# A change to a kernel

A Trainium2 kernel in Tile. Each change is traced through the code before it is run; then its result is given, and at the end why.

## The inputs

The reference program's inputs, by name, type and shape:

~~~text
L0_attn_x: float32 [8, 512, 256]
L0_attn_conv_w: float32 [256, 1, 3]
L0_attn_maa_x: float32 [256]
L0_attn_maa_w: float32 [256]
L0_attn_maa_k: float32 [256]
L0_attn_maa_v: float32 [256]
L0_attn_maa_r: float32 [256]
L0_attn_maa_g: float32 [256]
L0_attn_maa_w1: float32 [256, 160]
L0_attn_maa_w2: float32 [5, 32, 256]
L0_attn_time_decay: float32 [256]
L0_attn_decay_w1: float32 [256, 64]
L0_attn_decay_w2: float32 [64, 256]
L0_attn_Wr: float32 [256, 256]
L0_attn_Wk: float32 [256, 256]
L0_attn_Wv: float32 [256, 256]
L0_attn_Wg: float32 [256, 256]
L0_attn_Wo: float32 [256, 256]
L0_attn_ln_w: float32 [256]
L0_attn_ln_b: float32 [256]
L0_attn_gate_w: float32 [256, 256]
L0_attn_gate_b: float32 [256]
L0_ffn_Wg: float32 [8, 256]
L0_ffn_W1: float32 [8, 704, 256]
L0_ffn_W2: float32 [8, 704, 256]
L0_ffn_W3: float32 [8, 256, 704]
L1_attn_norm1_w: float32 [256]
L1_attn_norm2_w: float32 [256]
L1_attn_g_wq: float32 [256, 256]
L1_attn_g_kv_down: float32 [256, 64]
L1_attn_g_k_up: float32 [64, 64]
L1_attn_g_v_up: float32 [64, 64]
L1_attn_g_wo: float32 [256, 256]
L1_attn_l_wq: float32 [256, 256]
L1_attn_l_wk: float32 [256, 64]
L1_attn_l_wv: float32 [256, 64]
L1_attn_l_wo: float32 [256, 256]
L1_ffn_router_w: float32 [16, 256]
L1_ffn_correction_bias: float32 [16]
L1_ffn_gate_w: float32 [16, 256, 64]
L1_ffn_up_w: float32 [16, 256, 64]
L1_ffn_down_w: float32 [16, 64, 256]
L1_ffn_shared_gate_w: float32 [512, 256]
L1_ffn_shared_up_w: float32 [512, 256]
L1_ffn_shared_down_w: float32 [256, 512]
~~~

## The kernel

This version passes the check below. Parts that the changes do not touch are left out, as marked.

~~~python
from contextlib import ExitStack
import numpy as np
import concourse.bass as bass
import concourse.tile as tile
from concourse import mybir
from concourse._compat import with_exitstack
F32 = mybir.dt.float32
I32 = mybir.dt.int32
AF = mybir.ActivationFunctionType
ALU = mybir.AluOpType
AX = mybir.AxisListType
PSUM = bass.MemoryType.PSUM
DRAM = bass.MemoryType.DRAM
P = 128
B, T, D = 8, 512, 256
NC = D // P
NT = T // P
H = 16
HD = 16
PAD = 2
E0, H0 = 8, 704
NJ0 = H0 // P
CH = 256
NS = CH // P
TOP0 = 2
NCH = B * T * TOP0 // CH + E0 - 1
NSLOT = NCH * CH
NTT = B * NT
GU0 = (2 * NJ0 + 1) * NC * P
DN0 = (NJ0 + 1) * D
# ... lines 31 to 37 left out
VECS = (
    "conv0", "conv1", "conv2", "maa_x", "maa_w", "maa_k", "maa_v", "maa_r", "maa_g",
    "time_decay", "ln_w", "ln_b", "gate_b", "norm1_w", "norm2_w",
)
VEC = {n: i for i, n in enumerate(VECS)}
_C = {}
_at = 0
for _n, _w in (
    ("ident", P), ("take", 32 + 24), ("mean", P), ("center", P), ("tri8", E0 * E0),
    ("before", P), ("fresh", E0 * NTT), ("full", T * B // CH), ("chunk", NCH), ("part", 1),
    ("tri16", E1 * E1), ("tri4", G1 * G1), ("causal", P), ("band", P + WIN),
    ("cos_g", NT * HD), ("sin_g", NT * HD), ("cos_l", NT * HD), ("sin_l", NT * HD),
# ... lines 50 to 54 left out
def constants():
# ... lines 56 to 58 left out
    def put(name, a):
        lo, hi = _C[name]
        out[:, lo:hi] = np.broadcast_to(np.asarray(a, f).reshape(-1, hi - lo), (P, hi - lo))
    put("ident", p == q)
    put("take", np.arange(32 + 24)[None, :] == 24 + p // HD)
    block = (p % 8 == q % 8).astype(f) / HD
    put("mean", block)
    put("center", (p == q).astype(f) - block)
# ... lines 67 to 69 left out
    put("fresh", np.arange(E0 * NTT)[None, :] % NTT != 0)
    put("full", np.arange(T * B // CH)[None, :] * CH)
    put("chunk", np.arange(NCH)[None, :])
# ... lines 73 to 76 left out
    for s, base in (("g", 1000000.0), ("l", 10000.0)):
        inv = f(1.0) / f(base) ** (np.arange(0, HD, 2, dtype=f) / f(HD))
        ang = np.arange(T, dtype=f)[:, None] * inv[None, :]
        cos = np.repeat(np.cos(ang), 2, axis=1)
        sin = np.stack([-np.sin(ang), np.sin(ang)], axis=-1).reshape(T, HD)
        for name, a in ((f"cos_{s}", cos), (f"sin_{s}", sin)):
            put(name, a.reshape(NT, P, HD).transpose(1, 0, 2).reshape(P, NT * HD))
    pick = (np.arange(E1)[:, None] == np.arange(E1 * H1)[None, :] // H1).astype(f)
    return out, pick
def by_value():
    row = np.arange(D)
    c, g, s, hh = row // P, row % P // 32, row % 32 // 8, row % 8
    return c * P + hh * HD + 4 * s + g
def bc(ap, axis, n):
    shape = list(ap.shape)
    shape.insert(axis, n)
# ... lines 93 to 106 stand in the diff
    vec_e, act_e, pool_e, pe = nc.vector, nc.scalar, nc.gpsimd, nc.tensor
    const = ctx.enter_context(tc.tile_pool(name="const", bufs=1))
    stream = ctx.enter_context(tc.tile_pool(name="stream", bufs=1, space=DRAM))
    small = ctx.enter_context(tc.tile_pool(name="small", bufs=2))
    cst = const.tile([P, FIRST_L1], F32, name="cst")
    act_e.dma_start(cst, a["cst"][:, :FIRST_L1])
    C = {n: cst[:, lo:hi] for n, (lo, hi) in _C.items() if hi <= FIRST_L1}
    ident = C["ident"]
    vecs = const.tile([P, len(VECS), NC], F32, name="vecs")
    act_e.dma_start(vecs, a["vecs"])
    wg0 = const.tile([P, NC, E0], F32, name="wg0")
    act_e.dma_start(wg0, a["wg0"])
    def V(name, c):
        return vecs[:, VEC[name], c : c + 1]
# ... lines 121 to 123 left out
    after = [stream.tile([T, D], F32, name=f"after{b}", tag=f"after{b}") for b in range(B)]
    outs = stream.tile([NSLOT, D], F32, name="outs")
    slot = [const.tile([P, NTT], I32, name=f"slot{i}", tag=f"slot{i}") for i in range(2)]
    wslot = [const.tile([P, NTT], F32, name=f"wslot{i}", tag=f"wslot{i}") for i in range(2)]
    mhalf = const.tile([P, NT * (H + KVH)], F32, name="mhalf")
    pool_e.memset(mhalf, -0.5)
    geps = const.tile([P, 1], F32, name="geps")
    vec_e.memset(geps, 1e-05 * 8.0**2)
    def rsqrt(o, x, n):
        pool_e.tensor_tensor(o, x, mhalf[:, :n], ALU.pow)
    def layer_norm(dst, src, tag):
# ... lines 135 to 140 left out
        vec_e.tensor_scalar(rs, mv[:, :, 1], 1e-05, None, ALU.add)
# ... lines 142 to 146 left out
    def chosen(dst, s, n, k, tri, tmp, tag, tags=None):
        rows = s.shape[1]
        tags = tags or (f"gt{n}", f"eq{n}")
        gt = tmp.tile([P, rows, n, n], F32, tag=tags[0], name=f"gt{n}_{tag}", bufs=1)
        eq = tmp.tile([P, rows, n, n], F32, tag=tags[1], name=f"eq{n}_{tag}", bufs=1)
        other, own = bc(s, 2, n), bc(s, 3, n)
        vec_e.tensor_tensor(gt, other, own, ALU.is_gt)
        vec_e.tensor_tensor(eq, other, own, ALU.is_equal)
        vec_e.tensor_tensor(
            eq.rearrange("p r i j -> p r (i j)"), eq.rearrange("p r i j -> p r (i j)"),
            bc(tri, 1, rows), ALU.mult,
        )
        vec_e.tensor_tensor(gt, gt, eq, ALU.add)
        vec_e.tensor_reduce(dst, gt, AX.X, ALU.add)
        vec_e.tensor_scalar(dst, dst, float(k), None, ALU.is_lt)
    def hidden_tile(xT, w, pool, hpool, tag):
        g = pool.tile([P, T], F32, tag="gu", name=f"g_{tag}")
        for c in range(NC):
            pe.matmul(g, w[:, 0, c * P : (c + 1) * P], xT[c], start=c == 0, stop=c == NC - 1)
        u = pool.tile([P, T], F32, tag="gu", name=f"u_{tag}")
        for c in range(NC):
            pe.matmul(u, w[:, 1, c * P : (c + 1) * P], xT[c], start=c == 0, stop=c == NC - 1)
        h = hpool.tile([P, T], F32, tag="h", name=f"h_{tag}")
        act_e.activation(h, g, AF.Silu)
# ... lines 171 to 185 stand in the diff
        m1w = keep.tile([P, NC, 160], F32, name="m1w")
        act_e.dma_start(m1w, a["maa_w1"])
        m2a = keep.tile([P, D], F32, name="m2a")
        act_e.dma_start(m2a, a["maa_w2"][0:P])
        m2b = keep.tile([96, D], F32, name="m2b")
        act_e.dma_start(m2b[64:, :], a["maa_w2"][P : P + 32])
        dw1 = keep.tile([P, NC, 64], F32, name="dw1")
        act_e.dma_start(dw1, a["decay_w1"])
        dw2 = keep.tile([64, D], F32, name="dw2")
        act_e.dma_start(dw2, a["decay_w2"])
        score = keep.tile([P, NTT, E0], F32, name="score")
        pick0 = keep.tile([P, NTT, E0], F32, name="pick0")
        slots = dram.tile([NSLOT, D], F32, name="slots", bufs=1)
        lines = [dram.tile([D, T], F32, name=f"xnT{b}", tag=f"xnT{b}", bufs=1) for b in range(B)]
        xns = [ex.tile([P, NT, D], F32, name=f"xn{b}", tag=f"xn{b}", bufs=1) for b in range(B)]
        def clear_slots():
            zero = rw.tile([P, D], F32, tag="t5a", name="zero")
            vec_e.memset(zero, 0.0)
            n = NSLOT // P
# ... lines 205 to 230 stand in the diff
            yield
        wrow = keep.tile([P, NCH], I32, name="wrow")
        def place():
            def tmp(shape, name, tag=None):
                return rw.tile(shape, F32, tag=tag or name, name=name, bufs=2 if tag == "gn" else 1)
            def flat(x):
                return x.rearrange("p t e -> p (t e)")
# ... lines 238 to 244 stand in the diff
            vec_e.tensor_copy(cnt, ps[:, 1, :].rearrange("p (t e) -> p e t", e=E0))
            vec_e.tensor_tensor_scan(
                out=flat(upto), data0=C["fresh"], data1=flat(cnt), initial=0.0,
                op0=ALU.mult, op1=ALU.add,
            )
            nf = T * B // CH
            over = tmp([P, E0, nf], "over", "gn")
            vec_e.tensor_tensor(over, bc(upto[:, :, NTT - 1], 2, nf), bc(C["full"], 1, E0), ALU.is_gt)
            ch, chto = tmp([P, E0], "ch"), tmp([P, E0], "chto")
            vec_e.tensor_reduce(ch, over, AX.X, ALU.add)
            vec_e.tensor_tensor_scan(
                out=chto, data0=one[:, :E0], data1=ch, initial=0.0, op0=ALU.mult, op1=ALU.add
            )
            past = tmp([P, NCH, E0], "past", "x")
            vec_e.tensor_tensor(past, bc(C["chunk"], 2, E0), bc(chto, 1, NCH), ALU.is_ge)
            own = tmp([P, NCH], "own")
            vec_e.tensor_reduce(own, past, AX.X, ALU.add)
            vec_e.tensor_scalar(own, own, float(E0 - 1), float(P), ALU.min, ALU.mult)
            vec_e.tensor_scalar(own, own, C["part"], None, ALU.add)
            vec_e.tensor_copy(wrow, own)
            vec_e.tensor_tensor(chto, chto, ch, ALU.subtract)
            vec_e.tensor_scalar(chto, chto, float(CH), None, ALU.mult)
            vec_e.tensor_tensor(upto, upto, cnt, ALU.subtract)
            vec_e.tensor_tensor(upto, upto, bc(chto, 2, NTT), ALU.add)
            pos = tmp([P, NTT, E0], "pos", "gn")
            vec_e.tensor_tensor(
                pos, ps[:, 0, :].rearrange("p (t e) -> p t e", e=E0),
                upto.rearrange("p e t -> p t e"), ALU.add,
            )
            at, low, high = tmp([P, NTT, E0], "at", "gt8"), tmp([P, NTT], "low"), tmp([P, NTT], "high")
            vec_e.tensor_scalar(at, pos, -1.0, float(NSLOT), ALU.mult, ALU.add)
            vec_e.tensor_tensor(at, at, pick0, ALU.mult)
            vec_e.tensor_reduce(low, at, AX.X, ALU.max)
            vec_e.tensor_scalar(low, low, -1.0, float(NSLOT), ALU.mult, ALU.add)
            vec_e.tensor_copy(slot[0], low)
            vec_e.tensor_tensor(at, pos, pick0, ALU.mult)
            vec_e.tensor_reduce(high, at, AX.X, ALU.max)
            vec_e.tensor_copy(slot[1], high)
            vec_e.tensor_tensor(at, pos, bc(high, 2, E0), ALU.is_equal)
            vec_e.tensor_tensor(at, at, pick0, ALU.mult)
            vec_e.tensor_tensor(pos, pick0, at, ALU.subtract)
# ... lines 286 to 356 stand in the diff
            pool_e.memset(xnT[:, :, 0:PAD], 0.0)
            pool_e.memset(xnT[:, :, PAD + T :], 0.0)
            nc.sync.dma_start(
# ... lines 360 to 365 stand in the diff
                return rw.tile([P, NC, T], F32, tag=tag, name=f"{tag}_{b}", bufs=bufs)
            def bank(name):
                return ps_rw.tile([P, T], F32, tag="rw", name=f"{name}_{b}")
            def project(w, xs, co, name):
                ps = bank(name)
                for c in range(NC):
                    pe.matmul(
                        ps, wmix[:, w, c, co * P : (co + 1) * P], xs[c],
                        start=c == 0, stop=c == NC - 1,
                    )
                return ps
            dx = big("dx", 1)
            for c in range(NC):
                o = dx[:, c, :]
# ... lines 380 to 392 stand in the diff
                vec_e.scalar_tensor_tensor(t, dxs[c], V("maa_x", c), xT[c], ALU.mult, ALU.add)
                xxx.append(t)
# ... lines 395 to 411 stand in the diff
                    if f < 4:
                        rows = slice(32 * f, 32 * f + 32)
# ... lines 414 to 560 stand in the diff
        hpool = l1.enter_context(tc.tile_pool(name="h1", bufs=8))
        ps_gu = l1.enter_context(tc.tile_pool(name="ps_gu1", bufs=2, space=PSUM))
        ps_sc = l1.enter_context(tc.tile_pool(name="ps_sc", bufs=4, space=PSUM))
        ps_o = l1.enter_context(tc.tile_pool(name="ps_o", bufs=1, space=PSUM))
        ps_m = l1.enter_context(tc.tile_pool(name="ps_m", bufs=1, space=PSUM))
        cst1 = keep.tile([P, NCONST - FIRST_L1], F32, name="cst1")
        act_e.dma_start(cst1, a["cst"][:, FIRST_L1:])
        for n, (lo, hi) in _C.items():
            if lo >= FIRST_L1:
                C[n] = cst1[:, lo - FIRST_L1 : hi - FIRST_L1]
        gq = keep.tile([P, NC, D], F32, name="gq")
        act_e.dma_start(gq, a["g_wq"])
        gdown = keep.tile([P, NC, 64], F32, name="gdown")
# ... lines 574 to 592 left out
        pool_e.memset(kpad, 0.0)
        def bank(name):
            return ps_m.tile([P, T], F32, tag="m", name=name)
        def transposed(src, name, outs):
            for c in range(NC):
                ps = bank(f"{name}{c}")
# ... lines 599 to 602 left out
                outs(c, ps)
        def rms_scale(x, name):
            sq = at.tile([P, NT, D], F32, tag="t2", name=f"sq_{name}")
            act_e.activation(sq, x, AF.Square)
            rs = small.tile([P, NT], F32, tag="rms", name=f"rms_{name}")
            vec_e.tensor_reduce(rs, sq, AX.X, ALU.add)
            vec_e.tensor_scalar(rs, rs, 1.0 / D, 1e-06, ALU.mult, ALU.add)
            rsqrt(rs, rs, NT)
            return rs
        def attention(x, xT, rs, window, name):
            NH = H + KVH
            qk = at.tile([P, NT, NH * HD], F32, tag="qk", name=f"qk_{name}")
            va = at.tile([P, NT, KVH, 32], F32, tag="va", name=f"va_{name}")
            pool_e.memset(va[:, :, :, HD : HD + 1], 1.0)
            pool_e.memset(va[:, :, :, HD + 1 :], 0.0)
            if not window:
                latT = at.tile([64, T], F32, tag="latT", name=f"latT_{name}")
                ps = bank(f"lat_{name}")
                for c in range(NC):
                    pe.matmul(
                        ps[:64, :], gdown[:, c, :], xT[:, c, :], start=c == 0, stop=c == NC - 1
                    )
                act_e.copy(latT, ps[:64, :])
            for t in range(NT):
                ps = bank(f"qkv{t}_{name}")
                cols = slice(t * P, (t + 1) * P)
                wq = lqkv if window else gq
                n = D + P if window else D
                for c in range(NC):
                    pe.matmul(
                        ps[:, :n], xT[:, c, cols], wq[:, c, :], start=c == 0, stop=c == NC - 1
# ... lines 634 to 637 left out
                act_e.activation(qk[:, t, :], ps[:, : NH * HD], AF.Copy, scale=sc)
                act_e.activation(
                    va[:, t, :, :HD],
                    ps[:, NH * HD : D + P].rearrange("p (h d) -> p h d", d=HD), AF.Copy, scale=sc,
                )
            s = "l" if window else "g"
            cos = C[f"cos_{s}"].rearrange("p (n d) -> p n d", d=HD)
            sin = C[f"sin_{s}"].rearrange("p (n d) -> p n d", d=HD)
            qk4 = qk.rearrange("p n (h d) -> p n h d", d=HD)
            t1 = at.tile([P, NT, NH, HD], F32, tag="t1", name=f"t1_{name}")
            t2 = at.tile([P, NT, NH, HD], F32, tag="t2", name=f"t2_{name}")
            vec_e.tensor_tensor(t1, qk4, bc(cos, 2, NH), ALU.mult)
            for i in range(2):
                vec_e.tensor_tensor(
                    t2[:, :, :, i::2], qk4[:, :, :, 1 - i :: 2], bc(sin[:, :, i::2], 2, NH),
                    ALU.mult,
                )
            vec_e.tensor_tensor(t1, t1, t2, ALU.add)
            sq = at.tile([P, NT, NH, HD], F32, tag="t2", name=f"sqk_{name}")
            act_e.activation(sq, t1, AF.Square)
            rn = at.tile([P, NT, NH], F32, tag="rn", name=f"rn_{name}")
            vec_e.tensor_reduce(rn, sq, AX.X, ALU.add)
            vec_e.tensor_scalar(rn, rn, 1.0 / HD, 1e-06, ALU.mult, ALU.add)
# ... lines 661 to 663 left out
            vec_e.tensor_tensor(
                qn.rearrange("p n (h d) -> p n h d", d=HD), t1[:, :, :H, :],
                bc(rn[:, :, :H], 3, HD), ALU.mult,
            )
            for odd in range(2):
                view = kpad[:, :, odd, :].rearrange("p n (k w) -> p n k w", w=4 * HD)
                for rep in range(2):
                    at0 = rep * 2 * HD + odd * HD
                    vec_e.tensor_tensor(
                        view[:, :, :, at0 : at0 + HD], t1[:, :, H:, :], bc(rn[:, :, H:], 3, HD),
# ... lines 674 to 676 left out
            transposed(qn, f"qT_{name}", lambda c, ps: act_e.copy(qT[:, c, :], ps))
            kT = []
            for odd in range(2):
                kt = at.tile([P, NC, T], F32, tag=f"kT{odd}", name=f"kT{odd}_{name}", bufs=2)
                transposed(
                    kpad[:, :, odd, :], f"kT{odd}_{name}",
                    lambda c, ps, kt=kt: vec_e.tensor_copy(kt[:, c, :], ps),
                )
                kT.append(kt)
# ... lines 686 to 689 left out
            mask = C["band" if window else "causal"]
            for c in range(NC):
                for odd in range(2):
                    o = ps_o.tile([P, T], F32, tag="o", name=f"o{c}{odd}_{name}")
                    for kts in units:
                        tag = f"{c}{odd}{kts[0]}_{name}"
# ... lines 696 to 702 left out
                        for kt, n, a0 in zip(kts, ns, ats):
                            q0 = kt * P
                            for i in range(4):
                                rows = slice(32 * i, 32 * i + 32)
                                pe.matmul(
                                    scs[i][:, a0 : a0 + n], kT[odd][rows, c, q0 : q0 + P],
                                    qT[rows, c, q0 : q0 + n], start=a0 == 0,
                                    stop=True, skip_group_check=True,
                                )
                        for i in range(4):
                            act_e.activation(pt[:, i, :end], scs[i][:, :end], AF.Exp, scale=0.25)
                        if window:
                            for n, a0 in zip(ns, ats):
                                vec_e.tensor_tensor(
                                    pt[:, :, a0 : a0 + n], pt[:, :, a0 : a0 + n],
                                    bc(mask[:, :n], 1, 4), ALU.mult,
                                )
                        else:
                            for a0 in ats:
                                vec_e.tensor_tensor(
                                    pt[:, :, a0 : a0 + P], pt[:, :, a0 : a0 + P], bc(mask, 1, 4),
                                    ALU.mult,
                                )
                        for kt, n, a0 in zip(kts, ns, ats):
# ... lines 727 to 734 left out
                    oT = at.tile([P, T], F32, tag="latT", name=f"oT{c}{odd}_{name}")
                    act_e.copy(oT, o)
                    ps = bank(f"oq{c}{odd}_{name}")
# ... lines 738 to 740 left out
                    rec = small.tile([P, NT, 4], F32, tag="rec", name=f"rec{c}{odd}_{name}")
                    vec_e.reciprocal(rec, oq[:, :, :, HD])
                    vec_e.tensor_tensor(
                        att6[:, :, c, :, odd, :], bc(rec, 3, HD), oq[:, :, :, :HD], ALU.mult
                    )
            attT = at.tile([P, NC, T], F32, tag="qn", name=f"attT_{name}")
            transposed(att, f"attT_{name}", lambda c, ps: act_e.copy(attT[:, c, :], ps))
            wo = lo_w if window else go
            for t in range(NT):
                ps = bank(f"wo{t}_{name}")
# ... lines 751 to 755 left out
                vec_e.tensor_tensor(x[:, t, :], x[:, t, :], ps[:, :D], ALU.add)
        def route(b, xT):
            ps = bank(f"lg_{b}")
            for t in range(NT):
                for c in range(NC):
                    pe.matmul(
                        ps[:, t * E1 : (t + 1) * E1], xT[:, c, t * P : (t + 1) * P], rtw[:, c, :],
                        start=c == 0, stop=c == NC - 1,
                    )
            def rt(n, tag):
                return at.tile([P, NT, n], F32, tag=tag, name=f"{tag}_{b}")
            s, sb, sel = rt(E1, "rs"), rt(E1, "rsb"), rt(E1, "rsel")
            gsel, gs = rt(G1, "rg"), rt(G1, "rgs")
            act_e.activation(s.rearrange("p n e -> p (n e)"), ps[:, : NT * E1], AF.Sigmoid)
            vec_e.tensor_tensor(sb, s, bc(cbias, 1, NT), ALU.add)
            def groups(x):
                return x.rearrange("p n (g e) -> p (n g) e", g=G1)
            chosen(groups(sel), groups(sb), E1 // G1, 2, C["tri4"], at, f"g{b}")
# ... lines 774 to 793 left out
        def ffn(b, xT, cT, acc):
            xs = [xT[:, c, :] for c in range(NC)]
            hs = []
            for j in range(NF1):
                h = hidden_tile(xs, w1[j], ps_gu, hpool, f"1_{b}_{j}")
                if j < NR1:
                    ps = ps_gu.tile([P, T], F32, tag="gu", name=f"cb_{b}_{j}")
# ... lines 801 to 803 left out
                if j % 6 == 5:
                    lo = j - 5
                    for t in range(NT):
                        y = ps_gu.tile([P, T], F32, tag="gu", name=f"y1_{b}_{j}_{t}")[:, :D]
# ... lines 808 to 813 left out
        def after_layer0(b):
            acc = at.tile([P, NT, D], F32, tag="acc", name=f"acc{b}", bufs=2)
            nc.sync.dma_start(acc, tokens(after[b]))
            for t in range(NT):
                n = b * NT + t
                for i in range(2):
                    y = at.tile([P, D], F32, tag="y0", name=f"y0_{n}_{i}", bufs=4)
                    pool_e.indirect_dma_start(
                        out=y, out_offset=None, in_=outs,
                        in_offset=bass.IndirectOffsetOnAxis(ap=slot[i][:, n : n + 1], axis=0),
# ... lines 824 to 828 left out
        for b in range(B):
# ... lines 830 to 833 left out
            xT = at.tile([P, NC, T], F32, tag="xT", name=f"xT_{b}", bufs=2)
            xg = at.tile([P, NC, T], F32, tag="xg", name=f"xg_{b}")
            def both(c, ps, xT=xT, xg=xg):
# ... lines 837 to 853 left out
def layouts(i):
    def rows(w):
        return np.ascontiguousarray(w.reshape(NC, P, -1).transpose(1, 0, 2))
    def hidden(gate, up, down):
        n = down.shape[0] // P
        cut = [w.reshape(NC, P, n, P).transpose(2, 1, 0, 3).reshape(n, P, D) for w in (gate, up)]
        return np.stack([*cut, down.reshape(n, P, D)], axis=2)
    def experts(gate, up, down):
        def cut(w, lo, hi):
            return w[:, lo:hi].reshape(E0, hi - lo, NC, P).transpose(0, 3, 2, 1)
        parts = []
        for j in range(NJ0):
            for w in (gate, up):
                parts.append(cut(w, j * P, (j + 1) * P).reshape(E0, P, D))
        half = [cut(w, NJ0 * P, H0) for w in (gate, up)]
        parts.append(np.concatenate(half, axis=3).reshape(E0, P, D))
        d = np.zeros((E0, NJ0 + 1, P, D), np.float32)
        dT = down.transpose(0, 2, 1)
        d[:, :NJ0] = dT[:, : NJ0 * P].reshape(E0, NJ0, P, D)
        d[:, NJ0, 64:] = dT[:, NJ0 * P :]
        dn = d.transpose(0, 2, 1, 3).reshape(E0 * P, DN0)
        return np.concatenate(parts, axis=2).reshape(E0 * P, GU0), dn
# ... lines 876 to 888 left out
    gu, dn = experts(f0["W1"], f0["W2"], f0["W3"])
# ... lines 890 to 938 left out
~~~

## The check

Each version is built for the chip and then run in the instruction-level simulator with its race detector on. The run must end, and the outputs must be finite and agree with the reference within bounds. A version can fail by a data race, a semaphore race, a deadlock, NaN or inf, wrong values, a read of memory that it has not written, or a refusal by the build. The simulator fills memory that was never written with NaN and refuses most reads of bytes that still belong to an earlier tile. Tile gives a tile its slot at its first write; tiles of one tag take their slots in the order in which the code first writes them, while other ready work may be reordered; a deadlock over slots is found when the kernel is built.

## Change 1, to the kernel above

~~~diff
--- before.py
+++ after.py
@@ -93,14 +93,18 @@
     return ap.unsqueeze(axis).to_broadcast(shape)
 def tokens(x):
     return x.rearrange("(n p) d -> p n d", p=P)
-def weave(lead, n, *sides):
-    for i in range(n):
-        next(lead, None)
-        for gen, m in sides:
-            for _ in range(m * (i + 1) // n - m * i // n):
-                next(gen, None)
-    for _ in lead:
-        pass
+class Turns:
+    def __init__(self):
+        self.running = []
+    def add(self, *gens):
+        self.running += gens
+    def turn(self):
+        for gen in list(self.running):
+            if next(gen, self) is self:
+                self.running.remove(gen)
+    def finish(self):
+        while self.running:
+            self.turn()
 @with_exitstack
 def two_layers(ctx: ExitStack, tc: tile.TileContext, a: dict, out: bass.AP):
     nc = tc.nc
@@ -171,15 +175,16 @@
         vec_e.tensor_tensor(h, h, u, ALU.mult)
         return h
     with ExitStack() as l0:
+        l0.enter_context(tc.manual_schedule())
         keep = l0.enter_context(tc.tile_pool(name="keep0", bufs=1))
         rw = l0.enter_context(tc.tile_pool(name="rw", bufs=1))
         ew = l0.enter_context(tc.tile_pool(name="ew", bufs=2))
-        hpool = l0.enter_context(tc.tile_pool(name="h0", bufs=5))
+        hpool = l0.enter_context(tc.tile_pool(name="h0", bufs=4))
         ex = l0.enter_context(tc.tile_pool(name="ex", bufs=2))
         dram = l0.enter_context(tc.tile_pool(name="dram", bufs=2, space=DRAM))
-        ps_gu = l0.enter_context(tc.tile_pool(name="ps_gu", bufs=3, space=PSUM))
-        ps_y = l0.enter_context(tc.tile_pool(name="ps_y", bufs=2, space=PSUM))
+        ps_gu = l0.enter_context(tc.tile_pool(name="ps_gu", bufs=4, space=PSUM))
         ps_rw = l0.enter_context(tc.tile_pool(name="ps_rw", bufs=2, space=PSUM))
+        ps_e = l0.enter_context(tc.tile_pool(name="ps_e", bufs=1, space=PSUM))
         ps_s = l0.enter_context(tc.tile_pool(name="ps_s", bufs=1, space=PSUM))
         wmix = keep.tile([P, 6, NC, D], F32, name="wmix")
         act_e.dma_start(wmix, a["wmix"])
@@ -205,26 +210,28 @@
             nc.sync.dma_start(slots.rearrange("(p n) d -> p n d", p=P), bc(zero, 1, n))
         def norm_and_route(b):
             xn = xns[b]
-            nc.sync.dma_start(xn, tokens(a["x"][b]))
             layer_norm(xn, xn, f"a{b}")
-            t = rw.tile([P, NC, T], F32, tag="z", name=f"xT_{b}")
-            xT = [t[:, c, :] for c in range(NC)]
+            yield
+            xT = []
             for c in range(NC):
-                ps = ps_rw.tile([P, T], F32, tag="rw", name=f"xt_{b}_{c}")
+                ps = ps_gu.tile([P, T], F32, tag="gu", name=f"xt_{b}_{c}")
                 for t in range(NT):
                     pe.transpose(
                         ps[:, t * P : (t + 1) * P], xn[:, t, c * P : (c + 1) * P], ident
                     )
-                act_e.copy(xT[c], ps)
-                nc.sync.dma_start(lines[b][c * P : (c + 1) * P], xT[c])
-            yield
-            ps = ps_y.tile([P, T], F32, tag="y", name=f"sc_{b}")
+                t = rw.tile([P, T], F32, tag="kv", name=f"xT_{b}_{c}", bufs=3)
+                act_e.copy(t, ps)
+                nc.sync.dma_start(lines[b][c * P : (c + 1) * P], t)
+                xT.append(t)
+            yield
+            ps = ps_rw.tile([P, T], F32, tag="rw", name=f"sc_{b}")
             for t in range(NT):
                 for c in range(NC):
                     pe.matmul(
                         ps[:, t * E0 : (t + 1) * E0], xT[c][:, t * P : (t + 1) * P], wg0[:, c, :],
                         start=c == 0, stop=c == NC - 1,
                     )
+            yield
             s = score[:, b * NT : (b + 1) * NT, :]
             vec_e.tensor_copy(s.rearrange("p n e -> p (n e)"), ps[:, : NT * E0])
             chosen(pick0[:, b * NT : (b + 1) * NT, :], s, E0, TOP0, C["tri8"], rw, f"a{b}")
@@ -238,7 +245,7 @@
             n = NTT * E0
             one = tmp([P, P], "one", "gn")
             vec_e.memset(one, 1.0)
-            ps = ps_y.tile([P, 2, n], F32, tag="y", name="ranks")
+            ps = ps_gu.tile([P, 2, n], F32, tag="gu", name="ranks")
             pe.matmul(ps[:, 0, :], C["before"], flat(pick0), start=True, stop=True)
             pe.matmul(ps[:, 1, :], one, flat(pick0), start=True, stop=True)
             cnt, upto = tmp([P, E0, NTT], "cnt", "gt8"), tmp([P, E0, NTT], "upto", "eq8")
@@ -286,71 +293,97 @@
             for w, of in zip(wslot, (pos, at)):
                 vec_e.tensor_tensor(of, of, score, ALU.mult)
                 vec_e.tensor_reduce(w, of, AX.X, ALU.add)
-        def scatter(b):
-            for t in range(NT):
+        def scatter():
+            for n in range(NTT):
                 for i in range(2):
-                    at = slot[i][:, b * NT + t : b * NT + t + 1]
                     pool_e.indirect_dma_start(
-                        out=slots, out_offset=bass.IndirectOffsetOnAxis(ap=at, axis=0),
-                        in_=xns[b][:, t, :], in_offset=None,
-                    )
-        def expert_chunk(i):
-            w = ew.tile([P, GU0], F32, tag="wgu", name=f"wgu_{i}", bufs=2)
-            wd = ew.tile([P, DN0], F32, tag="wdn", name=f"wdn_{i}", bufs=1)
-            for to, of in ((w, a["w0_gu"]), (wd, a["w0_dn"])):
-                pool_e.indirect_dma_start(
-                    out=to, out_offset=None, in_=of,
-                    in_offset=bass.IndirectOffsetOnAxis(ap=wrow[:, i : i + 1], axis=0),
-                )
-            yield
-            rows = slice(i * CH, (i + 1) * CH)
-            xs = ex.tile([P, NS, D], F32, tag="xs", name=f"xs_{i}", bufs=3)
-            nc.sync.dma_start(xs, slots[rows].rearrange("(n p) d -> p n d", p=P))
-            ps = ps_y.tile([P, NC, CH], F32, tag="y", name=f"xsT_{i}")
+                        out=slots,
+                        out_offset=bass.IndirectOffsetOnAxis(ap=slot[i][:, n : n + 1], axis=0),
+                        in_=xns[n // NT][:, n % NT, :], in_offset=None,
+                    )
+                yield
+        def weights(i, name, of, n, bufs):
+            w = ew.tile([P, n], F32, tag=name, name=f"{name}_{i}", bufs=bufs)
+            pool_e.indirect_dma_start(
+                out=w, out_offset=None, in_=of,
+                in_offset=bass.IndirectOffsetOnAxis(ap=wrow[:, i : i + 1], axis=0),
+            )
+            return w
+        def load_slots(i):
+            xs = ex.tile([P, NS, D], F32, tag="xs", name=f"xs_{i}", bufs=2)
+            nc.sync.dma_start(
+                xs, slots[i * CH : (i + 1) * CH].rearrange("(n p) d -> p n d", p=P)
+            )
+            return xs
+        def turned(i, xs):
+            ps = ps_gu.tile([P, NC, CH], F32, tag="gu", name=f"xsT_{i}")
             for c in range(NC):
                 for n in range(NS):
                     pe.transpose(
                         ps[:, c, n * P : (n + 1) * P], xs[:, n, c * P : (c + 1) * P], ident
                     )
-            xT = ex.tile([P, NC, CH], F32, tag="xT", name=f"xsT_{i}")
-            act_e.copy(xT, ps)
-            def hidden(o, at):
-                for c in range(NC):
-                    pe.matmul(
-                        o, w[:, at + c * P : at + (c + 1) * P], xT[:, c, :],
-                        start=c == 0, stop=c == NC - 1,
-                    )
-            hs = []
-            for j in range(0, NJ0 + 1, 2):
-                g = ps_gu.tile([P, 2, CH], F32, tag="gu", name=f"g_{i}_{j}")
-                u = ps_gu.tile([P, 2, CH], F32, tag="gu", name=f"u_{i}_{j}")
-                h = hpool.tile([P, 2, CH], F32, tag="h", name=f"h_{i}_{j}")
-                whole = min(2, NJ0 - j)
-                for k in range(whole):
-                    hidden(g[:, k, :], 2 * (j + k) * D)
-                if whole == 1:
-                    hidden(g[:, 1, :], 2 * NJ0 * D)
-                for k in range(whole):
-                    hidden(u[:, k, :], (2 * (j + k) + 1) * D)
-                act_e.activation(h[:, :whole, :], g[:, :whole, :], AF.Silu)
-                vec_e.tensor_tensor(h[:, :whole, :], h[:, :whole, :], u[:, :whole, :], ALU.mult)
-                if whole == 1:
-                    act_e.activation(h[64:, 1, :], g[:64, 1, :], AF.Silu)
-                    vec_e.tensor_tensor(h[64:, 1, :], h[64:, 1, :], g[64:, 1, :], ALU.mult)
-                hs += [h[:, 0, :], h[:, 1, :]]
-                yield
-            y = ps_y.tile([P, NS, D], F32, tag="y", name=f"y_{i}")
-            for n in range(NS):
-                for j in range(NJ0 + 1):
-                    lo = 64 * (j == NJ0)
-                    pe.matmul(
-                        y[:, n, :], hs[j][lo:, n * P : (n + 1) * P],
-                        wd[lo:, j * D : (j + 1) * D], start=j == 0, stop=j == NJ0,
-                    )
-            ys = ex.tile([P, NS, D], F32, tag="xs", name=f"ys_{i}", bufs=3)
-            act_e.copy(ys, y)
-            nc.sync.dma_start(outs[rows].rearrange("(n p) d -> p n d", p=P), ys)
-            yield
+            return ps
+        def experts():
+            nxt = weights(0, "wgu", a["w0_gu"], GU0, 2)
+            ps = turned(0, load_slots(0))
+            yield
+            for i in range(NCH):
+                w, xps = nxt, ps
+                wd = weights(i, "wdn", a["w0_dn"], DN0, 1)
+                xT = ex.tile([P, NC, CH], F32, tag="xT", name=f"xsT_{i}", bufs=1)
+                act_e.copy(xT, xps)
+                if i + 1 < NCH:
+                    nxt = weights(i + 1, "wgu", a["w0_gu"], GU0, 2)
+                    xs = load_slots(i + 1)
+                yield
+                def hidden(o, at):
+                    for c in range(NC):
+                        pe.matmul(
+                            o, w[:, at + c * P : at + (c + 1) * P], xT[:, c, :],
+                            start=c == 0, stop=c == NC - 1,
+                        )
+                hs = [hpool.tile([P, 2, CH], F32, tag="h", name=f"h_{i}_{j}") for j in range(3)]
+                def product(j, g, u):
+                    n = 2 - j // 2
+                    vec_e.tensor_tensor(hs[j][:, :n, :], hs[j][:, :n, :], u[:, :n, :], ALU.mult)
+                    if n == 1:
+                        o = hs[j][64:, 1, :]
+                        vec_e.tensor_tensor(o, o, g[64:, 1, :], ALU.mult)
+                last = None
+                for j in range(3):
+                    g = ps_gu.tile([P, 2, CH], F32, tag="gu", name=f"g_{i}_{j}")
+                    hidden(g[:, 0, :], 4 * j * D)
+                    hidden(g[:, 1, :], (4 * j + 2) * D)
+                    if last:
+                        product(j - 1, *last)
+                    yield
+                    u = ps_gu.tile([P, 2, CH], F32, tag="gu", name=f"u_{i}_{j}")
+                    n = 2 - j // 2
+                    for k in range(n):
+                        hidden(u[:, k, :], (4 * j + 2 * k + 1) * D)
+                    act_e.activation(hs[j][:, :n, :], g[:, :n, :], AF.Silu)
+                    if n == 1:
+                        act_e.activation(hs[j][64:, 1, :], g[:64, 1, :], AF.Silu)
+                    last = g, u
+                    yield
+                product(2, *last)
+                if i + 1 < NCH:
+                    ps = turned(i + 1, xs)
+                yield
+                y = ps_gu.tile([P, NS, D], F32, tag="gu", name=f"y_{i}")
+                for n in range(NS):
+                    for j in range(NJ0 + 1):
+                        lo = 64 * (j == NJ0)
+                        pe.matmul(
+                            y[:, n, :], hs[j // 2][lo:, j % 2, n * P : (n + 1) * P],
+                            wd[lo:, j * D : (j + 1) * D], start=j == 0, stop=j == NJ0,
+                        )
+                    yield
+                ys = ex.tile([P, NS, D], F32, tag="ys", name=f"ys_{i}", bufs=1)
+                act_e.copy(ys, y)
+                nc.sync.dma_start(
+                    outs[i * CH : (i + 1) * CH].rearrange("(n p) d -> p n d", p=P), ys
+                )
         made = {}
         def projections(b):
             xnT = rw.tile([P, NC, T + 2 * PAD], F32, tag="xnT", name=f"xnT_{b}")
@@ -360,6 +393,8 @@
                 xnT[:, :, PAD : PAD + T], lines[b].rearrange("(c p) t -> p c t", p=P)
             )
             xT = [xnT[:, c, PAD : PAD + T] for c in range(NC)]
+            for _ in range(3):
+                yield
             def shifted(c, s):
                 return xnT[:, c, PAD + s : PAD + s + T]
             def big(tag, bufs=2):
@@ -380,13 +415,13 @@
                 vec_e.tensor_scalar(o, xT[c], V("conv1", c), None, ALU.mult)
                 vec_e.scalar_tensor_tensor(o, shifted(c, -1), V("conv0", c), o, ALU.mult, ALU.add)
                 vec_e.scalar_tensor_tensor(o, shifted(c, 1), V("conv2", c), o, ALU.mult, ALU.add)
+                yield
             dxs = [dx[:, c, :] for c in range(NC)]
-            yield
             sig = big("sig")
+            pss = [project(5, dxs, co, f"gate{co}") for co in range(NC)]
+            yield
             for co in range(NC):
-                ps = project(5, dxs, co, f"gate{co}")
-                act_e.activation(sig[:, co, :], ps, AF.Sigmoid, bias=V("gate_b", co))
-            yield
+                act_e.activation(sig[:, co, :], pss[co], AF.Sigmoid, bias=V("gate_b", co))
             xxx = []
             for c in range(NC):
                 t = rw.tile([P, T], F32, tag="xf", name=f"xxx{c}_{b}", bufs=4)
@@ -395,17 +430,23 @@
             t5a = rw.tile([P, T], F32, tag="t5a", name=f"t5a_{b}")
             th = rw.tile([96, T], F32, tag="th", name=f"th_{b}")
             t5b = th[64:, :]
-            for t5, lo, r0, r1 in ((t5a, 0, 0, P), (t5b, P, 64, 96)):
+            yield
+            both = ((t5a, 0, 0, P), (t5b, P, 64, 96))
+            pss = []
+            for _, lo, r0, r1 in both:
                 ps = bank(f"t5{lo}")
                 for c in range(NC):
                     pe.matmul(
                         ps[r0:r1, :], m1w[:, c, lo : lo + r1 - r0], xxx[c],
                         start=c == 0, stop=c == NC - 1,
                     )
+                pss.append(ps)
+            yield
+            for (t5, _, r0, r1), ps in zip(both, pss):
                 act_e.activation(t5, ps[r0:r1, :], AF.Tanh)
             yield
             def mixed(f, name):
-                xs = []
+                pss, xs = [], []
                 for c in range(NC):
                     ps = bank(f"m{f}{c}")
                     cols = slice(c * P, (c + 1) * P)
@@ -414,147 +455,191 @@
                         pe.matmul(ps, m2a[rows, cols], t5a[rows, :], start=True, stop=True)
                     else:
                         pe.matmul(ps, m2b[64:, cols], t5b, start=True, stop=True)
+                    pss.append(ps)
+                yield
+                for c in range(NC):
                     t = rw.tile([P, T], F32, tag="xf", name=f"xf{f}{c}_{b}", bufs=4)
-                    vec_e.scalar_tensor_tensor(t, ps, V(name, c), dxs[c], ALU.add, ALU.mult)
+                    vec_e.scalar_tensor_tensor(t, pss[c], V(name, c), dxs[c], ALU.add, ALU.mult)
                     pool_e.tensor_tensor(t, t, xT[c], ALU.add)
                     xs.append(t)
+                yield
+                yield
                 return xs
-            v = big("v")
-            xs = mixed(2, "maa_v")
-            yield
+            def projected(f, w, name, tag):
+                xs = yield from mixed(f, f"maa_{name}")
+                pss = [project(w, xs, co, f"{name}{co}") for co in range(NC)]
+                yield
+                return big(tag), pss
+            v, pss = yield from projected(2, 2, "v", "v")
             for co in range(NC):
-                act_e.copy(v[:, co, :], project(2, xs, co, f"v{co}"))
+                act_e.copy(v[:, co, :], pss[co])
             vd = dram.tile([D, T], F32, tag="vd", name=f"vd_{b}")
             nc.sync.dma_start(vd.rearrange("(c p) t -> p c t", p=P), v)
             yield
-            k = big("k")
-            xs = mixed(1, "maa_k")
-            yield
+            k, pss = yield from projected(1, 1, "k", "k")
             for co in range(NC):
-                act_e.mul(k[:, co, :], project(1, xs, co, f"k{co}"), -1.0)
+                act_e.mul(k[:, co, :], pss[co], -1.0)
             yield
             d = rw.tile([P, NC, T + 1], F32, tag="d", name=f"d_{b}", bufs=2)
             pool_e.memset(d[:, :, T:], 0.0)
             dT = d[:, :, :T]
-            xs = mixed(0, "maa_w")
-            yield
+            xs = yield from mixed(0, "maa_w")
             ps = bank("dw")
             for c in range(NC):
                 pe.matmul(ps[:64, :], dw1[:, c, :], xs[c], start=c == 0, stop=c == NC - 1)
+            yield
             act_e.activation(th[:64, :], ps[:64, :], AF.Tanh)
+            yield
+            pss = []
             for co in range(NC):
-                ps = bank(f"w{co}")
-                pe.matmul(ps, dw2[:, co * P : (co + 1) * P], th[:64, :], start=True, stop=True)
-                act_e.activation(dT[:, co, :], ps, AF.Exp, bias=V("time_decay", co))
+                pss.append(bank(f"w{co}"))
+                pe.matmul(
+                    pss[co], dw2[:, co * P : (co + 1) * P], th[:64, :], start=True, stop=True
+                )
+            yield
+            for co in range(NC):
+                act_e.activation(dT[:, co, :], pss[co], AF.Exp, bias=V("time_decay", co))
             act_e.activation(dT, dT, AF.Exp, scale=-1.0)
             yield
             q = rw.tile([P, NC, T + 1], F32, tag="v", name=f"q_{b}", bufs=2)
             vec_e.tensor_scalar(q, d, 1.0, -1e-12, ALU.subtract, ALU.min)
             vec_e.scalar_tensor_tensor(q, d, 1.0, q, ALU.add, ALU.mult)
+            yield
             dq = big("dq")
             for c in range(NC):
                 vec_e.reciprocal(dq[:, c, :], q[:, c, :T])
                 yield
             vec_e.tensor_tensor(dq, dq, q[:, :, 1:], ALU.mult)
             vec_e.tensor_tensor(dq, dq, dT, ALU.mult)
+            yield
             vec_e.tensor_tensor(k, k, q[:, :, 1:], ALU.mult)
             yield
-            r = big("r")
-            xs = mixed(3, "maa_r")
-            yield
+            r, pss = yield from projected(3, 0, "r", "r")
             for co in range(NC):
-                act_e.copy(r[:, co, :], project(0, xs, co, f"r{co}"))
-            yield
-            g = big("g")
-            xs = mixed(4, "maa_g")
-            yield
+                act_e.copy(r[:, co, :], pss[co])
+            yield
+            g, pss = yield from projected(4, 3, "g", "g")
             for co in range(NC):
-                act_e.activation(g[:, co, :], project(3, xs, co, f"g{co}"), AF.Silu)
+                act_e.activation(g[:, co, :], pss[co], AF.Silu)
             made[b] = vd, sig, k, d, dq, r, g
-            yield
-        def scans(b):
-            vd, sig, k, d, dq, r, g = made.pop(b)
-            def bank(name):
-                return ps_rw.tile([P, T], F32, tag="rw", name=f"{name}_{b}")
-            x = rw.tile([P, NT, D], F32, tag="x", name=f"x_{b}")
-            nc.sync.dma_start(x, tokens(a["x"][b]))
-            NV = 2
-            z = rw.tile([P, NC, T], F32, tag="z", name=f"z_{b}")
-            for c in range(NC):
-                y = ps_s.tile([P, T], F32, tag="ys", name=f"ys{c}_{b}")
+        NV = 2
+        STEPS = P // (P // HD) // NV
+        def spread(b, c, vg):
+            kv = rw.tile([P, NV, T], F32, tag="kv", name=f"kv{c}{vg}_{b}", bufs=3)
+            for hh in range(P // HD):
+                row = c * P + hh * HD + vg * NV
+                nc.sync.dma_start(
+                    kv[hh * HD : (hh + 1) * HD], bc(made[b][0][row : row + NV, :], 0, HD)
+                )
+            return kv
+        def scans(turns):
+            todo = [(b, c, vg) for b in range(B) for c in range(NC) for vg in range(STEPS)]
+            kvs = {todo[0]: spread(*todo[0])}
+            sums = None
+            for n, (b, c, vg) in enumerate(todo):
+                if c == vg == 0:
+                    x = rw.tile([P, NT, D], F32, tag="x", name=f"x_{b}")
+                    z = rw.tile([P, NC, T], F32, tag="z", name=f"z_{b}")
+                    if b + 1 < B:
+                        turns.add(projections(b + 1))
+                _, _, k, d, dq, r, _ = made[b]
                 dc, qc, kc, rc = d[:, c, 1:], dq[:, c, :], k[:, c, :], r[:, c, :]
-                for vg in range(HD // NV):
-                    kv = rw.tile([P, NV, T], F32, tag="kv", name=f"kv{c}{vg}_{b}", bufs=3)
-                    for hh in range(P // HD):
-                        row = c * P + hh * HD + vg * NV
-                        nc.sync.dma_start(
-                            kv[hh * HD : (hh + 1) * HD],
-                            bc(vd[row : row + NV, :], 0, HD),
-                        )
-                    vec_e.tensor_tensor(kv, kv, bc(kc, 1, NV), ALU.mult)
-                    for i in range(NV):
-                        vec_e.tensor_tensor_scan(
-                            out=kv[:, i, :], data0=qc, data1=kv[:, i, :], initial=0.0,
-                            op0=ALU.mult, op1=ALU.add,
-                        )
-                        vec_e.tensor_tensor_scan(
-                            out=kv[:, i, ::-1], data0=dc[:, ::-1], data1=kv[:, i, ::-1],
-                            initial=0.0, op0=ALU.mult, op1=ALU.add,
-                        )
-                    vec_e.tensor_tensor(kv, kv, bc(rc, 1, NV), ALU.mult)
+                kv = kvs.pop((b, c, vg))
+                vec_e.tensor_tensor(kv, kv, bc(kc, 1, NV), ALU.mult)
+                if sums:
+                    sums()
+                if vg == 0:
+                    y = ps_s.tile([P, T], F32, tag="ys", name=f"ys{c}_{b}")
+                if n + 1 < len(todo) and (todo[n + 1][0] in made):
+                    kvs[todo[n + 1]] = spread(*todo[n + 1])
+                yield
+                for i in range(NV):
+                    vec_e.tensor_tensor_scan(
+                        out=kv[:, i, :], data0=qc, data1=kv[:, i, :], initial=0.0,
+                        op0=ALU.mult, op1=ALU.add,
+                    )
+                    vec_e.tensor_tensor_scan(
+                        out=kv[:, i, ::-1], data0=dc[:, ::-1], data1=kv[:, i, ::-1],
+                        initial=0.0, op0=ALU.mult, op1=ALU.add,
+                    )
+                    yield
+                vec_e.tensor_tensor(kv, kv, bc(rc, 1, NV), ALU.mult)
+                def sums(b=b, c=c, vg=vg, kv=kv, y=y, z=z, x=x):
                     for i in range(NV):
                         r0, at = (vg * NV + i) % 4 * 32, (vg * NV + i) // 4
                         pe.matmul(
                             y[r0 : r0 + 32, :], C["take"][:, 24 - 8 * at : 56 - 8 * at],
                             kv[:, i, :], start=at == 0, stop=at == 3, skip_group_check=True,
                         )
-                    yield
-                yg = rw.tile([P, T], F32, tag="gn", name=f"yg{c}_{b}", bufs=2)
-                vec_e.tensor_tensor(yg, sig[:, c, :], y, ALU.mult)
-                yc = bank(f"yc{c}")
-                pe.matmul(yc, C["center"], yg, start=True, stop=True)
-                sq = rw.tile([P, T], F32, tag="gn", name=f"sq{c}_{b}", bufs=2)
-                act_e.activation(sq, yc, AF.Square)
-                var = bank(f"var{c}")
-                pe.matmul(var, C["mean"], sq, start=True, stop=True)
-                sd = rw.tile([P, T], F32, tag="gn", name=f"sd{c}_{b}", bufs=2)
-                act_e.activation(sd, var, AF.Sqrt, bias=geps)
-                vec_e.reciprocal(sd, sd)
-                zc = z[:, c, :]
-                vec_e.tensor_tensor(zc, sd, yc, ALU.mult)
-                vec_e.tensor_scalar(zc, zc, V("ln_w", c), V("ln_b", c), ALU.mult, ALU.add)
-                pool_e.tensor_tensor(zc, zc, g[:, c, :], ALU.mult)
-            for t in range(NT):
-                ps = bank(f"o{t}")
-                for c in range(NC):
-                    pe.matmul(
-                        ps[:, :D], z[:, c, t * P : (t + 1) * P], wmix[:, 4, c, :],
-                        start=c == 0, stop=c == NC - 1,
-                    )
-                vec_e.tensor_tensor(x[:, t, :], x[:, t, :], ps[:, :D], ALU.add)
+                    if vg == STEPS - 1:
+                        turns.add(ending(b, c, y, z, x))
+                yield
+            sums()
+        def ending(b, c, y, z, x):
+            _, sig, _, _, _, _, g = made[b]
+            if c == 0:
+                nc.sync.dma_start(x, tokens(a["x"][b]))
+            yg = rw.tile([P, T], F32, tag="gn", name=f"yg{c}_{b}", bufs=2)
+            vec_e.tensor_tensor(yg, sig[:, c, :], y, ALU.mult)
+            yield
+            yc = ps_e.tile([P, T], F32, tag="e", name=f"yc{c}_{b}")
+            pe.matmul(yc, C["center"], yg, start=True, stop=True)
+            yield
+            sq = rw.tile([P, T], F32, tag="gn", name=f"sq{c}_{b}", bufs=2)
+            act_e.activation(sq, yc, AF.Square)
+            yield
+            var = ps_rw.tile([P, T], F32, tag="rw", name=f"var{c}_{b}")
+            pe.matmul(var, C["mean"], sq, start=True, stop=True)
+            yield
+            sd = rw.tile([P, T], F32, tag="gn", name=f"sd{c}_{b}", bufs=2)
+            act_e.activation(sd, var, AF.Sqrt, bias=geps)
+            yield
+            vec_e.reciprocal(sd, sd)
+            yield
+            zc = z[:, c, :]
+            vec_e.tensor_tensor(zc, sd, yc, ALU.mult)
+            vec_e.tensor_scalar(zc, zc, V("ln_w", c), V("ln_b", c), ALU.mult, ALU.add)
+            pool_e.tensor_tensor(zc, zc, g[:, c, :], ALU.mult)
+            yield
+            if c + 1 < NC:
+                return
+            made.pop(b)
+            yield
+            for t in range(0, NT, 2):
+                ps = ps_e.tile([P, 2, D], F32, tag="e", name=f"o{t}_{b}")
+                for i in range(2):
+                    for k in range(NC):
+                        pe.matmul(
+                            ps[:, i, :], z[:, k, (t + i) * P : (t + i + 1) * P], wmix[:, 4, k, :],
+                            start=k == 0, stop=k == NC - 1,
+                        )
+                yield
+                vec_e.tensor_tensor(x[:, t : t + 2, :], x[:, t : t + 2, :], ps, ALU.add)
             nc.sync.dma_start(tokens(after[b]), x)
-            yield
-        def experts():
-            for i in range(NCH):
-                yield from expert_chunk(i)
-        def fronts():
-            for b in range(B):
-                yield from norm_and_route(b)
-        NPRO, NSCAN = 16, 2 * HD // 2
+        def idle(n):
+            for _ in range(n):
+                yield
+        def then(*gens):
+            for gen in gens:
+                yield from gen
         clear_slots()
-        front = fronts()
-        for _ in range(2):
-            next(front)
-        weave(front, 2 * B - 2, (projections(0), NPRO))
+        for b in range(B):
+            nc.sync.dma_start(xns[b], tokens(a["x"][b]))
+        turns = Turns()
+        for b in range(B):
+            turns.add(norm_and_route(b))
+            turns.turn()
+            if b == 3:
+                turns.add(projections(0))
+            turns.turn()
+        for _ in range(3):
+            turns.turn()
         place()
-        for b in range(B):
-            scatter(b)
-        ffn0 = experts()
-        for b in range(B):
-            sides = [(ffn0, 5 * NCH // (B - 1) + 1)]
-            if b + 1 < B:
-                sides.append((projections(b + 1), NPRO))
-            weave(scans(b), NSCAN, *sides)
+        turns.finish()
+        turns.add(then(scatter(), experts()))
+        for _ in scans(turns):
+            turns.turn()
+        turns.finish()
     with ExitStack() as l1:
         keep = l1.enter_context(tc.tile_pool(name="keep1", bufs=1))
         at = l1.enter_context(tc.tile_pool(name="at", bufs=1))
~~~

### Trace

1. Hunks in the diff's order.
 - `weave` becomes the class `Turns`.
 - `manual_schedule()` is entered for layer 0. h0 goes from 5 to 4 bufs, ps_gu from 3 to 4, ps_y goes, and ps_e arrives with one bank.
 - `norm_and_route` splits into four segments, uses tag "kv" for xT, "gu" for transposes and "rw" for scores.
 - `place` takes "ranks" from "gu".
 - `scatter` becomes a generator. Expert chunks become one pipelined generator `experts` (tags wgu, wdn, xs, ys, xT, h, gu).
 - `projections` gets more yields, with reads of PSUM one turn after the matmuls.
 - `scans` splits into `spread`, `scans`, `sums` and `ending`. The driver is rewritten.

2. PSUM banks. ps_gu 4 + ps_rw 2 + ps_e 1 + ps_s 1 = 8 banks, exactly the eight of 2 KiB. Tile `ranks` is 2 × 256 × 4 = 2048 bytes; `g`, `u`, `y`, `xsT` and `o{t}` are each 512 fp32. All fit one bank. SBUF: h, xs and xT each drop one 2 KiB buffer and ys adds one, so the total shrinks.

3. Does `place()` read pick0 before every batch has written it? The generator has three yields, hence four segments. Batch 7 gets its two turns in the loop, then `for _ in range(3)` gives three more: five turns. The fourth segment writes score and pick0 before `place()`. Closed. Batch 0 stores its lines in turn 1, and `projections(0)` loads them in turn 7.

4. Tag "kv" in `norm_and_route`: two tiles are written in segment 2 and read by the score matmuls in segment 3, one turn later. The next batch writes its pair a turn after that. At most two of three slots are live.

5. Expert indices. For j=0, g takes offsets 0 and 2·D, u takes D and 3·D. For j=2, g takes 8·D and 10·D, u takes 9·D only. The old code gave 2·4·D, 2·NJ0·D = 10·D and 9·D. `hs[2][64:, 1]` is written by Silu from `g[:64, 1]` and multiplied by `g[64:, 1]`; the read at j=5 is `hs[2][64:, 1]`. Rows 0 to 63 of that half are never read. Matches.

6. Expert slots. Tag gu in chunk i: xsT_i is freed by the copy, then g0, u0, g1, u1, g2, u2. `product(j-1)` comes after g_j, so u of the previous step plus the new g make two live at most. At y, xsT(i+1) and y are live. Tag h: y_i has read all three before h_{i+1}_0. wdn with one buffer: wd_i is read by `y` before the next chunk's load is coded. wgu with two: w_{i-1} is finished when i+1 loads. xT with one: the next copy follows the u2 matmuls and y. All references go backwards.

7. Is `made[b+1]` ready? Each scan step has four yields and a batch has 16 steps, so 64 turns. Counting `projections`: 3 idle, conv 3 and 4, gate 5 and 6, t5 7 and 8, v 9 to 13, k 14 to 18, w 19 to 25, q 26, reciprocals 27 and 28, 29 and 30, r 31 to 35, g 36 to 40. `made[b]` is set in segment 40. At n=15 of a batch the test `in made` holds, so `spread` fills `kvs` and `pop` finds it. Batch 0 is finished by `turns.finish()`.

8. Does `made.pop(b)` come too early? `ending(b,1)` is added in the first segment of batch b+1, reads `made[b]` in the next turn, and pops at its segment 7. No spread for b remains. The closure `sums` binds b, c, vg, kv, y, z, x as defaults, so rebinding y for the next c does no harm.

9. Single-buffer tiles of the ending. ys: the ending's first segment reads it in the turn in which it is added, four turns before the next `sums`. yc holds ps_e in segments 1 to 6 and o0 comes at 8. o2 follows the add that reads o0. x_b is loaded at turn 32 and x_{b-1} is stored at turn 10. z_b is first written at turn 38. gn: yg, sq, sd, each third first write follows the last read of the first. Double-buffered sig, k, d, dq, r, g: batch b+1 writes after the readers of b-1 are coded.

10. Tag "rw" has two slots. Are three ever live in code order? `projections(0)` starts at turn 7, so gate0 and gate1 are written at turn 12. Batch 5 reaches its score matmul at turn 12 too, later in the list. `sc_5` wants a slot while the sigmoid that frees gate0 is coded at turn 13. The same occurs at turns 14 and 16. In scans, `var0` is written at turn 35 and read at 36 by the Sqrt, while `m40` and `m41` come earlier in turn 36.

11. Is that a cycle? TensorE stands at `sc_5` and waits for the ScalarE sigmoid of gate0. That sigmoid needs only gate0's matmuls, which stand before `sc_5` on TensorE, and nothing on ScalarE ahead of it reads `sc_5`. For `m41`, the Sqrt needs only `var0`, matmuls issued a turn before; the ScalarE work between comes from experts' earlier PE work. With independent queues there is no cycle. A builder that hands out slots in one global order could reject it; no printed line shows that it does.

12. Accumulation groups. g's two halves run one after the other in a bank, as do o's halves; the first half is complete before the second `start`. The Trainium skill's PSUM page says the flag clears bits and not data, so the finished half survives. In `y[r0:r0+32]` the four row groups sit in distinct quadrants, with start at at==0.

13. DRAM order: clear, scatter, load of slots, outs and vd all pass through tiles in code order, so the dependency tracking covers them. Operands: the new add takes x from SBUF and one PSUM input, within the one-PSUM-input rule of the PSUM page. GpSimd still touches only SBUF.

14. Forecast. The riskiest new access is the third live "rw" tile at turns 12 and 36. It closes because the freeing sigmoid and Sqrt depend only on earlier TensorE work; the remaining risk is a slot deadlock reported at the build. Everything else closes, so a pass is expected with moderate confidence.

Verdict before the run: it passes the check (chance of passing: 62 in 100).

### Result

The version passed the check. It also gave the right result on a Trainium2 chip.

## Why change 1 passed

A near version read memory that it had not written, or went out of bounds:

~~~text
RuntimeError: Attempt to read data for sbuf tensor pick0_131 (id: 22) accessed memory that's partially uninitialized
~~~

From that version to this one:

~~~diff
--- before.py
+++ after.py
@@ -633,4 +633,6 @@
                 turns.add(projections(0))
             turns.turn()
+        for _ in range(3):
+            turns.turn()
         place()
         turns.finish()
~~~

The easiest place to break is `place()`, whose first matmul reads `flat(pick0)` over all 32 token columns. Only the fourth segment of `norm_and_route(b)` writes a batch's four columns, through `chosen(pick0[:, b * NT : (b + 1) * NT, :], ...)`. A batch enters the list and gets two turns in its own loop trip and two in the next. After the loop batch 6 has therefore had four turns, but batch 7 only two: its layer norm and its transposes. The three turns of `for _ in range(3): turns.turn()` give it the score matmuls in the first and the copy and `chosen` in the second. The third is spare for this purpose.

Without these lines the program calls `place()` first, and `turns.finish()` would write the last four columns of `pick0` too late. The near version lacks exactly this loop, and its message names `pick0_131` as "partially uninitialized": 28 columns written, 4 not. The likely reader is the first matmul on `flat(pick0)`, since the message names no instruction. The deciding rule comes from the code, that the write must be issued before the read, and the message confirms it. Tile orders accesses by the order in which the code issues them and cannot supply a later write.

The trace in hindsight. The forecast was right. Step 3 decided it: batch 7's two turns plus three reach the fourth segment before `place()`. Two details are false. Step 3 says "The generator has three yields, hence four segments"; a `yield` also follows `chosen`, so there are four yields, and the fourth segment is still the writing one. Step 8 says the ending "reads `made[b]` in the next turn"; the driver calls `turns.turn()` right after the scan segment that added it, so it is the same turn, as step 9 states. The other turn counts hold when counted from 0: gate matmuls and `sc_5` at 12, `made` set in segment 40. The pass settles the doubt of steps 10, 11 and 14 about a third "rw" tile. Step 14 ranks that doubt above the `pick0` order, which the near run shows was the fragile one.

To carry over. When a phase is cut into generator segments advanced in turns, count for the last item added how many segments have run before the first reader of the whole buffer, and check that the segment that writes it is among them.
